# A change to a kernel

A Trainium2 kernel in Tile. Each change is traced through the code before it is run; then its result is given, and at the end why.

## The inputs

From the reference program:

~~~python
kernel_name = 'mk_hybrid_d2_jaxref_r8_9a4760'
~~~

The reference program's inputs, by name, type and shape:

~~~text
L0_attn_a_x: float32 [2, 512, 512]
L0_attn_a_Wq_d: float32 [512, 12]
L0_attn_a_bq_d: float32 [12]
L0_attn_a_W_qk: float32 [12, 128]
L0_attn_a_b_qk: float32 [128]
L0_attn_a_Wkv_d: float32 [512, 4]
L0_attn_a_bkv_d: float32 [4]
L0_attn_a_Wv_u: float32 [4, 512]
L0_attn_a_bv_u: float32 [512]
L0_attn_a_Wo: float32 [512, 512]
L0_attn_a_bo: float32 [512]
L0_attn_b_Wq: float32 [4096, 512]
L0_attn_b_Wkr: float32 [512, 512]
L0_attn_b_Wdk: float32 [512, 512]
L0_attn_b_Wupk: float32 [512, 512]
L0_attn_b_Wupv: float32 [1024, 512]
L0_attn_b_Wo: float32 [512, 4096]
L0_ffn_weight: float32 [512, 512]
L0_ffn_bias: float32 [512]
L0_ffn_lora_A: float32 [3, 16, 512]
L0_ffn_lora_B: float32 [3, 512, 16]
L0_ffn_lora_start_indices: int32 [4]
L1_attn_a_wq_a: float32 [192, 512]
L1_attn_a_q_norm_w: float32 [192]
L1_attn_a_wq_b: float32 [6144, 192]
L1_attn_a_wkv_a: float32 [128, 512]
L1_attn_a_kv_norm_w: float32 [64]
L1_attn_a_wkv_b: float32 [8192, 64]
L1_attn_a_wo: float32 [512, 4096]
L1_attn_b_qkv_w: float32 [512, 1536]
L1_attn_b_qkv_b: float32 [1536]
L1_attn_b_out_w: float32 [512, 512]
L1_attn_b_out_b: float32 [512]
L1_ffn_W_base: float32 [512, 512]
L1_ffn_b_base: float32 [512]
L1_ffn_W_router: float32 [8, 512]
L1_ffn_A: float32 [8, 16, 512]
L1_ffn_B: float32 [8, 512, 16]
~~~

## The kernel

This version passes the check below. Parts that the changes do not touch are left out, as marked.

~~~python
from contextlib import ExitStack
import numpy as np
import concourse.bass as bass
import concourse.tile as tile
from concourse import mybir
from concourse._compat import with_exitstack
from concourse.masks import make_identity
F32 = mybir.dt.float32
F32R = mybir.dt.float32r
I32 = mybir.dt.int32
AF = mybir.ActivationFunctionType
ALU = mybir.AluOpType
AX = mybir.AxisListType
B, S, D = 2, 512, 512
P = 128
NT = S // P
KC = D // P
NTILES = B * NT
H = 32
class Block:
# ... lines 21 to 31 left out
        self.held = None
# ... lines 33 to 66 left out
    def load(self, src, shape, tag, bufs=None, dtype=F32, pool=None):
# ... lines 68 to 110 left out
            self.tc.tile_pool(name="held", bufs=1, space=bass.MemoryType.PSUM)
        )
        self.held = psum.tile([P, 8, 512], F32, tag="held", name="held")
# ... lines 114 to 116 left out
        self.held = None
# ... lines 118 to 120 left out
    def sm(self, width, tag, bufs=None):
# ... lines 122 to 137 left out
    def centred(self, t, bias=None, known=None):
# ... lines 139 to 141 left out
        self.latest = nc.vector.tensor_scalar(
# ... lines 143 to 155 left out
        at = self.PLACE[t % NT] if back else t % NT
# ... lines 157 to 170 left out
    def add_to_x(self, t, ps):
        self.latest = self.nc.vector.tensor_tensor(self.x[t], ps, self.x[t], ALU.add).ins
# ... lines 173 to 177 left out
    def exponents(self, q, keys, probs):
        nc = self.nc
        total = self.sm(NT, "total")
        for qt in range(NT):
# ... lines 182 to 184 left out
            for i in range(4):
                at = self.PLACE[qt] * P + 32 * i
                a, b = (lo + 32 * i, hi) if qt % 2 else (lo, hi - P + 32 * i + 32)
                nc.tensor.matmul(
                    ps[32 * i : 32 * i + 32, a - lo : b - lo],
                    q[:, at : at + 32],
                    keys[:, a:b],
# ... lines 192 to 261 left out
        for r in range(4):
            for i in range(4):
                self.nc.sync.dma_start(
                    out=blocks[32 * i : 32 * i + 32, :, r], in_=v[32 * r : 32 * r + 32]
                )
    @staticmethod
    def run_ordered(n, lead, order, score, maxima, transposed, values, after, opening, extra):
        scores = iter([(u, j, g) for u in range(n) for j in (0, 3, 1, 2) for g in (0, 2, 1, 3)])
        for i in range(lead):
            score(*next(scores))
        for u in range(-1, n):
            left = [(j, g) for j in range(NT) for g in (1, 3, 0, 2)] if u >= 0 else []
            for step in order if u >= 0 else opening:
                if step == "S":
                    at = next(scores, None)
                    if at:
                        score(*at)
                elif step == "X":
                    extra()
                elif step == "T" and left:
                    transposed(u, *left.pop(0))
                elif step == "M" and u + 1 < n:
                    maxima(u + 1)
                elif step == "|" and u > 0:
                    after(u - 1)
            if u >= 0:
                values(u)
        after(n - 1)
    @staticmethod
    def in_order(n, order, do):
        steps = [(s[0], int(s[1]), int(s[2]), int(s[3:])) if s != "|" else s for s in order.split()]
        for p in range(-3, n + 3):
            for step in steps:
                if step == "|":
                    if p > -3:
                        do(p, step)
                elif 0 <= p + step[3] < n:
                    do(p + step[3], *step[:3])
def attn_latent_small(k, a):
    nc, tc = k.nc, k.tc
    with ExitStack() as ctx:
        lp = ctx.enter_context(tc.tile_pool(name="a", bufs=2))
        one = lambda shape, tag, dtype=F32: lp.tile(shape, dtype, tag=tag, name=tag, bufs=1)
        wqd = k.load(a["a_wqd"], [P, KC, P], "w3", 6)
        wkvd = k.load(a["a_wkvd"], [P, KC, P], "w3", 6)
        wqk = k.load(a["a_wqk"], [P, 8, P], "w8", 5)
        bqd = k.load(a["a_bqd"], [P, 1], "a_bqd", 1, pool=lp)
        bkvc = k.load(a["a_bkvc"], [P, 1], "a_bkvc", 1, pool=lp)
        low = k.load(a["c_low"], [P, 4], "c_low", 1, pool=lp)
        k.load_x(1)
        wvT = k.load(a["a_wvT"], [P, KC, 4], "a_wvT", 1, pool=lp)
        own = k.load(a["c_own"], [P, KC, H], "c_own", 1, pool=lp)
        bvu = k.load(a["a_bvu"], [P, KC], "a_bvu", 1, pool=lp)
        wo = k.load(a["a_wo"], [P, KC, D], "w8", 5)
        bo = k.load_row(a["a_bo"], D, "bias")
        HIGH, LOW = 4, 17
        rest = one([P, P], "rest", F32R)
        unit = one([P, P], "unit", F32R)
        nm = [one([P, NT, P], f"nm{i}") for i in range(2)]
        keys = [one([P, S], f"keys{b}", F32R) for b in range(B)]
        qs = [one([P, 8, S], f"qs{b}", F32R) for b in range(B)]
        vals = [one([P, NT, 4, 32], f"vals{b}") for b in range(B)]
        folded = one([P, D], "folded")
        def fills():
            nc.gpsimd.tensor_scalar(rest, k.ident, low[:, 1:2], 1.0, ALU.mult, ALU.mult)
            nc.gpsimd.memset(nm[0], 0.0)
            nc.gpsimd.tensor_copy(unit, k.ident)
            for t in (nm[1], *vals):
                nc.gpsimd.memset(t, 0.0)
        def chained(ps, pairs):
            for i, (lhsT, rhs) in enumerate(pairs):
                nc.tensor.matmul(ps, lhsT, rhs, start=(i == 0), stop=(i == len(pairs) - 1))
                yield 1
        def halved(engine, out, full, at, tag="high"):
            top = lp.tile(list(out.shape), F32R, tag=tag, name="high", bufs=1 if tag != "high" else None)
            engine.tensor_scalar(top, full, low[:, at : at + 1], 1.0, ALU.mult, ALU.mult)
            return engine.tensor_tensor(out, full, top.bitcast(F32), ALU.add).ins
        fulls, cqs = {}, {}
        def latents(b):
            ps = k.turn()
# ... lines 342 to 348 stand in the diff
            full = one([P, S], "full")
            nc.vector.tensor_scalar(full, ps, bqd, 0.5, ALU.add, ALU.mult)
            cqs[b] = one([P, S], "cq", F32R)
            halved(nc.gpsimd if b else nc.vector, cqs[b], full, 2)
        def head(b, t):
            ps = k.turn()
            nc.tensor.matmul(ps, wqks[:, t], cqs[b], start=True, stop=True)
            if (b, t) == (0, 0):
                top = lp.tile([P, S], F32R, tag="high", name="high")
                nc.scalar.copy(top, ps)
                yield 1
                k.correct(ps, rest, top)
# ... lines 361 to 367 stand in the diff
        def latent_values(b):
            tp = k.turn()
            for t in range(NT):
                nc.tensor.transpose(tp[:, bass.ts(t, P)], fulls[b][:, bass.ts(t, P)], k.ident)
            part = tp.rearrange("p (t d) -> p t d", t=NT)[:, :, 0:5]
            for i in range(4):
                to = vals[b][:, :, i, 5 * i : 5 * i + 5]
                k.latest = nc.vector.tensor_copy(to, part).ins
            yield 1
        normal = {}
        def centre(*ts, bias=None):
            for t in ts:
                normal[t] = k.centred(t, bias and bias(), known.pop(t, None))
            yield 0
        def put(t, back=False):
# ... lines 383 to 389 stand in the diff
                wvT.unsqueeze(2).broadcast_to([P, KC, H, 4]),
                ALU.mult,
            )
            yield 0
            ps = k.turn()
            yield from chained(
                ps, [(wv_diag[:, c].rearrange("p h d -> p (h d)"), wo[:, c]) for c in range(KC)]
            )
            nc.scalar.copy(folded, ps)
        added = []
        def fold_bias():
            bv_rep = one([P, KC, P], "wv_diag")
            nc.vector.tensor_copy(bv_rep, bvu.unsqueeze(2).broadcast_to([P, KC, P]))
            yield 0
            ps = k.turn()
            yield from chained(ps, [(bv_rep[:, c], wo[:, c]) for c in range(KC)])
            bias = one([P, D], "bias_all")
            nc.vector.tensor_tensor(bias, ps, bo, ALU.add)
            added.append(bias)
        def add(t):
            with tc.issue_after(k.pooled):
                k.add_bias(t, added[0])
            yield 1
        quartets = [(b, half, i) for b in range(B) for half in range(2) for i in range(4)]
        last = len(quartets) - 1
        qm, probs, raws, ctxs = {}, {}, {}, {}
        rows = [slice(32 * g, 32 * g + 32) for g in range(4)]
        turns = {"S": 0, "T": 0}
        banks = {"S": (0, 1, 2), "T": (3, 4, 5)}
        of_values, other = 6, (7,)
        def own_bank(kind):
            turns[kind] = (turns[kind] + 1) % 3
            return k.held[:, banks[kind][turns[kind]]]
        def score(u, qt, g):
            b, half, i = quartets[u]
            ps = own_bank("S")
            nc.tensor.matmul(
                ps,
                qs[b][rows[g], 4 * half + i, bass.ts(qt, P)],
                keys[b][rows[g]],
                start=True,
                stop=True,
            )
            at = 32 * g + HIGH
            k.latest = nc.vector.tensor_reduce(
                nm[u % 2][:, qt, at : at + 1], ps, AX.X, ALU.max, negate=True
            ).ins
        def split(u):
            every = nm[u % 2].rearrange("p t (g e) -> p t g e", g=4)
            top = lp.tile([P, NT, 4], F32R, tag="top", name="top")
            nc.gpsimd.tensor_copy(top, every[:, :, :, HIGH])
            k.pooled = nc.gpsimd.tensor_tensor(
                every[:, :, :, LOW], every[:, :, :, HIGH], top.bitcast(F32), ALU.subtract
            ).ins
        def maxima(u, apart=False):
            b, half, i = quartets[u]
            tp = k.turn() if apart else own_bank("S")
            for qt in range(NT):
                nc.tensor.transpose(tp[:, bass.ts(qt, P)], nm[u % 2][:, qt], k.ident)
            k.correct(tp, unit, qs[b][:, 4 * half + i])
            t = lp.tile([P, S], F32R, tag="qm", name="qm")
            nc.scalar.copy(t, tp)
            qm[u] = t
        def transposed(u, kc, g):
            b, half, i = quartets[u]
            if (u, kc) not in probs:
                odd = kc % 2
                probs[u, kc] = lp.tile([P, 4, S], F32, tag="pT", name="pt") if odd else k.other()
            ps = own_bank("T")
            nc.tensor.matmul(
                ps, keys[b][rows[g], bass.ts(kc, P)], qm[u][rows[g]], start=True, stop=True
            )
            nc.scalar.activation(probs[u, kc][:, g], ps, AF.Exp)
        def values(u, kc, lo=0, hi=S):
            b, half, i = quartets[u]
            acc = k.held[:, of_values]
            pt = probs[u, kc]
            for g in range(4):
                nc.tensor.matmul(
                    acc[rows[g], lo:hi],
                    vals[b][:, kc, i],
                    pt[:, g, lo:hi],
                    start=(i == 0 and kc == 0),
                    stop=(i == 3 and kc == NT - 1),
                )
            if hi < S:
                return
            probs.pop((u, kc))
# ... lines 478 to 484 stand in the diff
            tp = k.turn()
            for qt in range(NT):
                nc.tensor.transpose(tp[:, bass.ts(qt, P)], raw[:, bass.ts(qt, P)], k.ident)
            part = tp.rearrange("p (n s) -> p n s", s=32)[:, :, 0:20].rearrange(
                "p n (i e) -> p n i e", e=5
            )
            inv = k.sm(64, "inv_all", 2).rearrange("p (t g) -> p t g", t=16)
            nc.vector.reciprocal(inv, part[:, :, :, 4])
            if half == 0:
                ctxs[b] = one([P, 2, 16, 4, 4], "ctx")
            nc.vector.tensor_tensor(
                ctxs[b][:, half],
                part[:, :, :, 0:4],
                inv.unsqueeze(3).broadcast_to([P, 16, 4, 4]),
                ALU.mult,
            )
            yield 1
        def project(u):
            b = quartets[u][0]
            view = ctxs[b].rearrange("p e (t g) i d -> p t e (g i d)", g=4)
            flat = one([P, NT, P], "wv_diag")
            nc.gpsimd.tensor_copy(flat.rearrange("p t (e f) -> p t e f", e=2), view)
            yield 1
            tp = k.turn()
            for t in range(NT):
                nc.tensor.transpose(tp[:, bass.ts(t, P)], flat[:, t], k.ident)
            ctxT = one([P, S], "ctxT")
            nc.scalar.copy(ctxT, tp)
            yield 1
            for t in range(NT):
                ps = k.turn()
                nc.tensor.matmul(ps, ctxT[:, bass.ts(t, P)], folded, start=True, stop=True)
                k.add_to_x(b * NT + t, ps)
                yield 1
        blocks = []
        def begin():
            with tc.issue_after(k.latest):
                blocks.append(AdaptedBlock(k, a))
            yield 0
        def adapt(m):
            for b in range(B):
                fill(2, k.ring[-1])
                blocks[0].adapt(m, b)
                yield 1
        def keep():
            blocks[0].keep()
            yield 0
        def product(t):
            block, ps = blocks[0], k.turn()
            yield from chained(
                ps, [(k.xT[0][:, c, bass.ts(t, P)], block.adapted[0][:, c]) for c in range(KC)]
            )
            k.add_to_x(t, ps)
        def following(u):
            b, half, i = quartets[u]
            if half == 0:
                return [divide(u)]
            if b == 1:
                return [divide(u)] + tail() + [project(u)]
            bias = lambda: blocks[0].bias
            pairs = []
            for t in (0, 2):
                pairs += [centre(t, t + 1, bias=bias), adapt(t), adapt(t + 1), put(t), put(t + 1)]
            return (
                [divide(u), begin(), project(u)]
                + pairs
                + [keep()]
                + [product(0), product(1), centre(0, 1), product(2), product(3)]
                + [put(0, True), put(1, True), centre(2, 3)]
            )
        def tail():
            return [put(2, True), put(3, True)]
        scores = iter(
            [(u, qt, p) for u in range(len(quartets)) for qt in range(NT) for p in range(2)]
        )
        def next_scores():
            at = next(scores, None)
            if at:
                u, qt, p = at
                for g in (2 * p, 2 * p + 1):
                    score(u, qt, g)
                if (qt, p) == (NT - 1, 1):
                    split(u)
        def run(pieces):
            for piece in pieces:
                for _ in piece:
                    pass
        def fill(n, bank):
            for _ in range(n):
                nc.tensor.matmul(k.held[:, bank], unit, keys[0], start=True, stop=True)
        def slices(cost):
            if not extra:
                fill(3, k.ring[-1])
            with tc.issue_after(first):
                while extra and cost > 0:
                    done = next(extra[0], None)
                    if done is None:
                        extra.pop(0)
                    else:
                        cost -= done
        k.ring = k.EVERY
        with tc.manual_schedule(engines={mybir.EngineType.PE, mybir.EngineType.DVE}):
            k.warm(30)
            ahead = [k.statistics(t) for t in range(3)]
            centred = [k.centred(t, known=ahead[t]) for t in range(2)]
            ahead.append(k.statistics(3))
            for t in range(NT):
                if t == 2:
                    centred += [k.centred(i, known=ahead[i]) for i in (2, 3)]
                k.place(t, centred[t], k.turn)
                k.warm(10 if t % 2 else 5)
            with tc.issue_after(k.root):
                fills()
                k.masks()
            k.ring = (3, 4, 5, 7)
            wqks = k.w.tile([P, 8, P], F32R, tag="w8", name="wqks", bufs=5)
            top = k.w.tile([P, 8, P], F32R, tag="w8", name="high", bufs=5)
            nc.vector.tensor_scalar(top, wqk, low[:, 3:4], 1.0, ALU.mult, ALU.mult)
            nc.vector.tensor_tensor(wqks, wqk, top.bitcast(F32), ALU.add)
            known = {t: k.statistics(t) for t in range(NT, NTILES - 1)}
            run([queries(0)])
            known[NTILES - 1] = k.statistics(NTILES - 1)
            run([latents(0)])
            first = k.latest
            for _ in head(0, 0):
                k.warm(5)
# ... lines 611 to 620 stand in the diff
            for n in range(12):
                next_scores()
                slices(1)
                fill(2, of_values)
                if n == 7:
                    with tc.issue_after(k.latest):
                        adapter_coefficients(k, a)
                if n == 8:
                    maxima(0)
            run(extra)
            extra = later
            k.ring = other
            for u in range(len(quartets)):
                if u == last:
# ... lines 635 to 641 stand in the diff
                        moved = True
                    for g in (2, 3) if step % 2 == 0 else (0, 1):
                        transposed(u, step // 2, g)
                    if step == 6 and not light and u < last:
                        maxima(u + 1)
                        moved = True
                    if second:
                        values(*second.pop(), S // 2, S)
                    if step % 2 == 0 and len(behind) > 1:
                        at = behind.pop(0)
                        ends = (quartets[at[0]][2], at[1]) in ((0, 0), (3, NT - 1))
                        if light and step < 6 and not ends:
                            values(*at, 0, S // 2)
                            second.append(at)
                        else:
                            values(*at)
                        if u == last:
                            slices(1)
                    else:
                        slices(2 if u == last else 1)
                    if step % 2:
                        behind.append((u, step // 2))
            k.ring = (0, 1, 2, 3, 4, 5, 7)
            for at in behind:
                values(*at)
            run(extra)
        k.ring = k.EVERY
        return blocks[0]
def adapter_coefficients(k, a):
    nc = k.nc
    k.coef = k.const.tile([P, 1], F32, tag="coef", name="coef")
    starts = k.load_row(a["f0_starts"], 4, "f0_starts", dtype=I32)
    rows = k.load(a["c_lora"], [P, 4], "c_lora", 1)
    startf = k.sm(4, "startf", 1)
    nc.vector.tensor_copy(startf, starts)
    c = k.sm(4, "le", 1)
    nc.vector.tensor_scalar(c, startf, rows[:, 3:4], None, ALU.is_le)
    r = k.sm(3, "rank", 1)
    both = k.sm(2, "adapter", 1)
    nc.vector.tensor_tensor(both, c[:, 1:3], c[:, 2:4], ALU.mult)
    nc.vector.tensor_tensor(r[:, 0:2], c[:, 1:3], both, ALU.subtract)
    nc.vector.tensor_copy(r[:, 2:3], both[:, 1:2])
    nc.vector.tensor_tensor(r, r, rows[:, 0:3], ALU.mult)
    nc.vector.tensor_reduce(k.coef, r, AX.X, ALU.add)
class AdaptedBlock:
    R = 48
    def __init__(self, k, a):
        self.k = k
        self.w = k.load(a["f0_w"], [P, KC, D], "w8", 5)
        self.la = k.load(a["f0_a"], [P, D], "w3", 6)
        self.lb = k.load(a["f0_b"], [P, D], "w3", 6)
        self.bias = k.load_row(a["f0_bias"], D, "bias")
        k.nc.vector.tensor_scalar(self.la, self.la, k.coef, None, ALU.mult)
        self.adapted = self.buffers()
    def buffers(self):
        return [
            self.k.w.tile([P, KC, D], F32, tag="w8", name="adapted", bufs=5) for b in range(B)
        ]
    def keep(self):
        k = self.k
        self.kept = [
            k.dram.tile([P, KC, D], F32, tag=f"kept{b}", name=f"kept{b}") for b in range(B)
        ]
        for b in range(B):
            k.nc.gpsimd.dma_start(out=self.kept[b], in_=self.adapted[b])
    def again(self, bias):
        k = self.k
        self.adapted = self.buffers()
        for b in range(B):
            k.nc.sync.dma_start(out=self.adapted[b], in_=self.kept[b])
        self.bias = k.load_row(bias, D, "bias")
    def adapt(self, m, b):
        k, nc = self.k, self.k.nc
        own = slice(64 * b, 64 * b + self.R)
        ps = k.turn()
        nc.tensor.matmul(ps, self.la[own, bass.ts(m, P)], self.lb[own], start=True, stop=True)
        nc.vector.tensor_tensor(self.adapted[b][:, m], ps, self.w[:, m], ALU.add)
    def product(self, b, t):
        k = self.k
        ps = k.turn()
# ... lines 722 to 746 left out
        self.k, self.sums, self.apart, self.of = k, sums, apart, {}
        self.held = [
            k.w.tile([P, 3, D // 2], F32, tag="w3", name="wo_sum", bufs=6) for i in range(2)
        ]
# ... lines 751 to 768 left out
        self.of[key] = {
            1: pair(b11), 2: pair(b21), 3: pair(b22), 4: pair(t4), 5: pair(t1), 6: t2, 7: pair(t3)
        }
# ... lines 772 to 786 left out
        after = n in (5, 6)
# ... lines 788 to 801 left out
def attn_gqa(k, a, bound, block):
    nc, tc = k.nc, k.tc
    G, J = 8, 4
    with ExitStack() as ctx:
        lp = ctx.enter_context(tc.tile_pool(name="b", bufs=2))
        one = lambda shape, tag: lp.tile(shape, F32, tag=tag, name=tag, bufs=1)
        wdk = k.load(a["b_wdk"], [P, KC, D], "w8", 5)
        tables = {}
        for n in ("cosq", "sinq", "cosk", "sink"):
            tables[n] = one([P, S], n)
# ... lines 812 to 824 left out
        def latents(b, m):
            if m == 0:
                ckvT[b] = one([P, KC, S], "ckvT")
            ps = k.turn()
            k.chain(ps, [(wdk[:, c, bass.ts(m, P)], k.xT[b][:, c]) for c in range(KC)])
            nc.scalar.copy(ckvT[b][:, m], ps)
# ... lines 831 to 837 left out
        keys, vals = {}, {}
        def prepare_keys(m):
# ... lines 840 to 854 left out
            keys[m] = kt
        def prepare_values(m):
# ... lines 857 to 865 left out
            latest[m] = vt
        def spread_values(m):
            vals[m] = lp.tile([P, S // 32, P], F32, tag="vals", name="vals", bufs=1)
            k.spread(latest.pop(m), vals[m])
        latest, qs, ctxs = {}, {}, {}
        turned = one([P, J * k.WIDE], "turned")
        tokens = lambda b, c, n: k.xT[b][:, 2 * c : 2 * c + 2, bass.ts(n, S // 2)]
        heads = lambda m, i, r, c: w[m]["wq"][:, 2 * c : 2 * c + 2, bass.ts(2 * i + r, P)]
        ends = [s.rearrange("p c s -> p (c s)")[:, k.TRIANGLE :] for s in k.spare]
        xs = [one([P, 2, S // 2], f"x_sum{i}") for i in range(3)]
# ... lines 876 to 883 left out
        def weight_sums(m, i):
# ... lines 885 to 887 left out
            a11, a12, a21, a22 = (heads(m, i, r, c) for r in range(2) for c in range(2))
# ... lines 889 to 897 left out
        def queries(m, i, part):
            b = groups[m][1]
            a11, a12, diff, a22, both, less, last = ws[m, i]
            x = lambda c, n: tokens(b, c, n)
            add = lambda out, ps, sb: nc.vector.tensor_tensor(out, ps, sb, ALU.add)
            copies = ends[0][:, :S]
            if part == 0:
                ps = k.turn()
                product(ps[:, first], a11, x(0, 0))
                product(ps[:, second], both, xs[0])
                nc.scalar.copy(copies, ps)
            elif part == 1:
                q0, q1 = qs[m, 2 * i], qs[m, 2 * i + 1] = [
                    lp.tile([P, S], F32, tag="q", name="q", bufs=3) for r in range(2)
                ]
                ps = k.turn()
                product(ps[:, first], less, xs[1])
                product(ps[:, second], diff, xs[2])
                add(q0[:, second], ps[:, first], copies[:, first])
                add(q1[:, first], ps[:, second], q0[:, second])
                for out, of in ((q0[:, second], q0[:, second]), (q1[:, second], q1[:, first])):
                    nc.gpsimd.tensor_tensor(out, of, copies[:, second], ALU.add)
            else:
                pair = q0, q1 = qs[m, 2 * i], qs[m, 2 * i + 1]
                ps = k.turn()
                product(ps[:, first], a12, x(1, 0))
                product(ps[:, second], a22, xs[3])
                add(q0[:, first], ps[:, first], copies[:, first])
                add(q1[:, first], ps[:, second], q1[:, first])
                ps = k.turn()
                product(ps[:, first], last, x(1, 1))
                add(q0[:, second], ps[:, first], q0[:, second])
                for q in pair:
                    t2 = k.work.tile([P, S], F32, tag="xn", name="t2")
                    sin = tables["sinq"]
                    nc.vector.tensor_tensor(t2[0:64], q[64:128], sin[64:128], ALU.mult)
                    nc.vector.tensor_tensor(t2[64:128], q[0:64], sin[0:64], ALU.mult)
                    mul = nc.gpsimd if m else nc.vector
                    mul.tensor_tensor(q, q, tables["cosq"], ALU.mult)
                    k.pooled = nc.gpsimd.tensor_tensor(q, q, t2, ALU.add).ins
        def softmax(m, j):
            probs = k.other().rearrange("p t s -> p (t s)")
            k.normalise(probs, k.exponents(qs.pop((m, j)), keys[m], probs), range(NT))
            return probs
        def values(m):
# ... lines 943 to 945 left out
            c = ctxs[m] = lp.tile([P, J, S], F32, tag="ctxT", name="ctxT", bufs=1)
# ... lines 947 to 967 left out
        def beside(m, j):
# ... lines 969 to 980 left out
            if m == G - 1 and j < 2:
                latents(1, 2 * j)
                latents(1, 2 * j + 1)
# ... lines 984 to 1021 left out
        with tc.manual_schedule(engines={mybir.EngineType.PE}):
# ... lines 1023 to 1025 left out
            def put(pair):
                for t, xn in pair:
                    k.place(t, xn, k.turn)
            pair = centre(0)
            latents(0, 0)
            with tc.issue_after(k.root):
                weight_sums(0, 0)
            latents(0, 1)
            latents(0, 2)
            put(pair)
            pair = centre(1)
            latents(0, 3)
# ... lines 1038 to 1041 left out
            put(pair)
            for part in range(3):
                queries(0, 0, part)
# ... lines 1045 to 1047 left out
            for n in range(len(units) + J):
                m, i = divmod((n + 2) // 2, 2)
                more = m < len(groups)
                if more:
                    queries(m, i, 2 * (n % 2))
                if n < len(units):
                    probs[n] = softmax(*units[n])
                if more and n % 2 == 0:
                    queries(m, i, 1)
# ... lines 1057 to 1063 left out
def attn_mla(k, a):
# ... lines 1065 to 1068 left out
    with ExitStack() as ctx:
        lp = ctx.enter_context(tc.tile_pool(name="m", bufs=2))
        one = lambda shape, tag: lp.tile(shape, F32, tag=tag, name=tag, bufs=1)
        wa = k.load(a["m_wa"], [P, KC, QL + KL + 64], "w8", 5)
        cosq, sinq = one([P, S], "cosq"), one([P, S], "sinq")
# ... lines 1074 to 1088 left out
        lat0 = [one([P, S], f"lat0_{b}") for b in range(B)]
        lat1 = [one([P, S], f"lat1_{b}") for b in range(B)]
        kT = [one([P, S], f"kT{b}") for b in range(B)]
        vals = [one([P, S // 32, KL], f"vals{b}") for b in range(B)]
# ... lines 1093 to 1179 left out
        def fold_values(grp, heads):
            if heads[0] == 0:
                ms[grp] = lp.tile([P, J, D], F32, tag="fold", name="fold", bufs=1)
            for j in heads:
# ... lines 1184 to 1192 left out
        def queries(u):
            grp, b, h = u
            v = ws[grp][h // J]
            j = slice(h % J, h % J + 2)
            cols = lambda t: t.rearrange("p j c -> p (j c)")
            lat, pe = k.turn(), k.turn()
            nc.tensor.matmul(lat, cols(v["lat"][:, j]), lat0[b], start=True, stop=False)
            nc.tensor.matmul(pe, cols(v["pe"][:, j]), lat0[b], start=True, stop=False)
            for ps, half in ((lat, slice(0, 64)), (pe, slice(64, 128))):
                nc.tensor.matmul(
                    ps, cols(v["rest"][half, j]), lat1[b][half], start=False, stop=True
                )
            pes[u] = pe
            for e in range(2):
                q = qs[grp, b, h + e] = lp.tile([P, S], F32, tag="q", name="q", bufs=4)
                nc.scalar.mul(q[0:64], lat[64 * e : 64 * e + 64], scale)
        def rotate(u, add=nc.gpsimd):
# ... lines 1210 to 1215 left out
            def rest():
                add.tensor_tensor(t2, t2, sinq, ALU.mult)
                for e in range(2):
                    half = slice(64 * e, 64 * e + 64)
                    k.pooled = add.tensor_tensor(
                        qs[grp, b, h + e][64:128], t1[half], t2[half], ALU.add
# ... lines 1222 to 1227 left out
        def values(grp, b):
# ... lines 1229 to 1240 left out
            c = ctxs[grp, b] = lp.tile([P, J, S], F32, tag="ctxT", name="ctxT", bufs=1)
# ... lines 1242 to 1254 left out
        def beside(m, h):
# ... lines 1256 to 1261 left out
            if last and h == 0:
                rows.extend(k.centred(t) for t in range(2))
            if last and h == 1:
                for t in range(2):
                    k.place(t, rows[t], k.turn)
                rows.extend(k.centred(t) for t in range(2, NT))
# ... lines 1268 to 1287 left out
        def opening():
# ... lines 1289 to 1313 left out
            queries(units[0])
            rotate(units[0], nc.vector)()
            transposed(1, LAST[0])
            for n in range(E):
                pair = n % 2 == 0
                if pair:
                    queries(units[n + 2])
# ... lines 1321 to 1343 left out
        with tc.manual_schedule(engines=engines):
            for n in range(E, len(units) + E):
                m, h = divmod(n, E)
                pair = n % 2 == 0 and n + 2 < len(units)
                if pair:
                    queries(units[n + 2])
# ... lines 1350 to 1463 left out
        k, bias = self.k, self.bias()
# ... lines 1465 to 1491 left out
        self.k.layernorm(t, self.k.turn, bias=self.added)
# ... lines 1493 to 1515 left out
class CausalBound:
# ... lines 1517 to 1523 left out
        self.row = k.w.tile([P, D], F32, tag="bias", name="bound", bufs=1)
# ... lines 1525 to 1535 left out
    def sum(self):
# ... lines 1537 to 1539 left out
        norm = k.sm(H, f"bound{len(self.norms)}", 1)[:1]
        k.nc.vector.tensor_reduce(
            norm, ps[:1].rearrange("p (h d) -> p h d", h=H), AX.X, ALU.add
# ... lines 1543 to 1555 left out
class HeadRooms:
    SPARE = 16
    def __init__(self, k, a, pool):
        self.k = k
        one = lambda shape, tag: pool.tile(shape, F32, tag=tag, name=tag, bufs=1)
        self.column = k.load(a["c_spare"], [P, 1], "c_spare", 1)
        self.q = one([P, 8, S], "qs")
        self.kk = one([P, 8, S], "ks")
        self.v = one([P, NT * H * 17 + 32], "vs")
        self.nm = [one([P, NT, P], f"nm{i}") for i in range(2)]
# ... lines 1566 to 1572 left out
def attn_mha(k, a, exact, rooms, experts):
# ... lines 1574 to 1578 left out
    with ExitStack() as ctx:
        lp = ctx.enter_context(tc.tile_pool(name="h", bufs=2))
# ... lines 1581 to 1590 left out
        v_of = lambda kc, head: v[:, (kc * H + head) * 17 : (kc * H + head) * 17 + 32]
# ... lines 1592 to 1596 left out
        def rotated(b, i, tt):
# ... lines 1598 to 1609 left out
            if tt % 2:
                half = slice(tt - 1, tt + 1)
                for n in range(8):
                    at = 32 * (n % 4)
                    nc.sync.dma_start(
                        out=every[i][at : at + 16, n // 4, half],
                        in_=fulls[i][16 * n : 16 * n + 16, half],
# ... lines 1617 to 1633 left out
        def values(b, t):
            ps = k.turn()
            k.chain(ps, [(k.xT[b][:, c, bass.ts(t, P)], wv[:, c]) for c in range(KC)])
            nc.vector.tensor_tensor(
                v[:, t * H * 17 : (t + 1) * H * 17].rearrange("p (h d) -> p h d", d=17)[:, :, 0:16],
# ... lines 1639 to 1642 left out
        def core(b, causal):
# ... lines 1644 to 1724 left out
                raws[u] = lp.tile([P, S], F32, tag="raw", name="raw")
# ... lines 1726 to 1747 left out
            ctxT = k.other()
            for c in range(T):
# ... lines 1750 to 1755 left out
                copy(ctxT[:, c], tp)
            for t in range(NT):
                ps = k.turn()
                k.chain(ps, [(ctxT[:, i, bass.ts(t, P)], wo[:, i]) for i in range(T)])
# ... lines 1760 to 1767 left out
def kernel_body(ctx: ExitStack, tc: tile.TileContext, a: dict, out: bass.AP):
# ... lines 1769 to 1776 left out
    with k.tc.tile_pool(name="f1", bufs=2) as own:
        experts = Experts(k, a, own)
        with k.tc.tile_pool(name="heads", bufs=1) as pool:
# ... lines 1780 to 1789 left out
def _constants():
# ... lines 1791 to 1793 left out
    c["c_own"] = (
        np.arange(H)[None, None, :] == (np.arange(KC)[None, :, None] * 8 + p[:, None, None] // 16)
    ).astype(f)
    at = p % 32
# ... lines 1798 to 1820 left out
    at = p % 64 // 32 * 16 + p % 16
# ... lines 1822 to 1833 left out
def _layout(i):
# ... lines 1835 to 1863 left out
    heads = lambda w, n: w.reshape(n, w.shape[0] // n, w.shape[1])
    groups = lambda w: w.transpose(0, 2, 1).reshape(8, KC, P, -1).transpose(0, 2, 1, 3)
    o["b_wdk"] = _kmajor(i["L0_attn_b_Wdk"].T)
    o["b_wq"] = groups(heads(i["L0_attn_b_Wq"], 8))
    wkr, wupk = heads(i["L0_attn_b_Wkr"], 8), heads(i["L0_attn_b_Wupk"], 8)
# ... lines 1869 to 1871 left out
    o["b_wupv"] = groups(heads(i["L0_attn_b_Wupv"], 8))
# ... lines 1873 to 1920 left out
~~~

## The check

Each version is built for the chip and then run in the instruction-level simulator with its race detector on. The run must end, and the outputs must be finite and agree with the reference within bounds. A version can fail by a data race, a semaphore race, a deadlock, NaN or inf, wrong values, a read of memory that it has not written, or a refusal by the build. The simulator fills memory that was never written with NaN and refuses most reads of bytes that still belong to an earlier tile. Tile gives a tile its slot at its first write; tiles of one tag take their slots in the order in which the code first writes them, while other ready work may be reordered; a deadlock over slots is found when the kernel is built.

## Change 1, to the kernel above

~~~diff
--- before.py
+++ after.py
@@ -342,7 +342,7 @@
             yield from chained(ps, [(wkvd[:, c], k.xT[b][:, c]) for c in range(KC)])
             full = fulls[b] = one([P, S], "full")
             nc.vector.tensor_scalar(full, ps, bkvc, None, ALU.add)
-            k.latest = halved(nc.gpsimd if b else nc.vector, keys[b], full, 0, "wv_diag")
+            k.latest = halved(nc.gpsimd if b else nc.vector, keys[b], full, 0, "high" if b else "wv_diag")
         def queries(b):
             ps = k.turn()
             yield from chained(ps, [(wqd[:, c], k.xT[b][:, c]) for c in range(KC)])
@@ -361,7 +361,7 @@
                 nc.scalar.copy(qs[b][:, t], ps)
                 yield 0
                 return
-            full = one([P, S], "wv_diag")
+            full = one([P, S], "ctxT" if t % 2 else "wv_diag")
             nc.scalar.copy(full, ps)
             halved(nc.gpsimd, qs[b][:, t], full, 1)
             yield 1
@@ -383,7 +383,7 @@
             k.place(t, normal.pop(t), k.turn, back)
             yield 1
         def fold():
-            wv_diag = one([P, KC, H, 4], "wv_diag")
+            wv_diag = one([P, KC, H, 4], "ctxT")
             nc.vector.tensor_tensor(
                 wv_diag,
                 own.unsqueeze(3).broadcast_to([P, KC, H, 4]),
@@ -478,7 +478,8 @@
             if i == 3 and kc == NT - 1:
                 raws[u] = one([P, S], "raw")
                 nc.scalar.copy(raws[u], acc)
-                extra.extend(following(u))
+                at = len(extra) if half else 1
+                extra[at:at] = following(u)
         def divide(u):
             b, half, i = quartets[u]
             raw = raws.pop(u)
@@ -611,10 +612,11 @@
             fill(2, of_values)
         extra = [centre(NT, NT + 1), head(0, 1), head(0, 2), head(0, 3), put(NT), put(NT + 1)]
         extra += [centre(NT + 2, NT + 3), latent_values(0), head(0, 4), put(NT + 2)]
-        extra += [put(NT + 3), head(0, 5), head(0, 6), head(0, 7)]
+        extra += [put(NT + 3)]
+        others = [head(0, t) for t in range(5, 8)]
         heads = [head(1, t) for t in range(8)]
         adds = [add(t) for t in range(NTILES)]
-        later = [queries(1), latents(1), *heads[:4], latent_values(1)]
+        later = [*others, queries(1), latents(1), *heads[:4], latent_values(1)]
         later += [fold_bias(), *heads[4:], fold(), *adds]
         behind, second = [], []
         with tc.manual_schedule(engines={mybir.EngineType.PE}):
@@ -635,7 +637,7 @@
                     k.ring = (0, 1, 2, 7)
                 moved = False
                 for step in range(8):
-                    light = not extra or extra[0] in heads + adds
+                    light = not extra or extra[0] in others + heads + adds
                     next_scores()
                     if step == 7 and not moved and u < last:
                         maxima(u + 1, light)
~~~

### Trace

1. The hunks, in order.
 - `latents`: the `halved` temporary of `keys[b]` takes tag "high" for b=1, and stays "wv_diag" for b=0.
 - `head`: `full` takes tag "ctxT" for odd t, "wv_diag" for even t.
 - `fold`: its `wv_diag` tile takes tag "ctxT".
 - `values`: `following(u)` goes in at index 1 of `extra` for half 0, at the end for half 1.
 - The opening list loses `head(0, 5..7)`, which become `others` at the front of `later`.
 - `light` also accepts `others`.

2. Sizes. `full` is [P, 512] F32, 2048 bytes per partition. Fold's tile is 4·32·4 = 512 elements, 2048 bytes. "ctxT" in `project` is [P, S], 2048 bytes. "high" already holds [P, S] F32R with the pool's 2 slots, and `halved` passes `bufs=None` for "high" as before. No tag grows. Engines are unchanged: ACT writes `full` from PSUM, GpSimd reads it in SBUF, and GpSimd never gets the PSUM operand.

3. Can a one-slot tag be taken while an older tile still has a reader later in the code? In "ctxT" the order is head(0,1), (0,3), (0,5), (0,7), head(1,1), (1,3), (1,5), (1,7), fold, project(7), project(15). Each head writes and reads `full` before `yield 1`. Fold's tile lives across yields, but `slices` advances only `extra[0]` until it returns None, so no other generator touches the tag in between. The same holds for `bv_rep` in "wv_diag" and for `flat`/`ctxT` in `project`. An insertion at index 1 never displaces the running generator. If `extra` were empty, `extra[1:1] =` would simply append. These suspicions close.

4. Other one-slot tiles crossed by the moved heads: `cqs[b] = one([P, S], "cq", F32R)`. `head(0, 5..7)` reads `cqs[0]`; if `queries(1)` came first, its write would wait for later reads. `later = [*others, queries(1), ...]` keeps the heads first. `fulls[0]` shares "full" with `queries(1)`; its reader `latent_values(0)` stays in the opening list, and `run(extra)` finishes that list before `extra = later`.

5. Is `qs[0][:, 5]` written before its first score? `next_scores` makes 8 calls per u, 12 of them before the main loop. So main step 4 of u begins score(u+2), and score(5) begins at u=3 step 4. Slice costs: an even step with `len(behind) > 1` runs values and no slice unless u is last. In u=0, `behind` reaches 2 before step 4, so slices run at steps 0, 1, 2, 3, 5, 7: six. Each later u gives four, at its odd steps. Before u=3 step 4, 6+4+4+2 = 16 units are spent. `head(0, t)` with t>0 costs 1, so all three are traced in the first three slices. Score(5), (6) and (7) find them written.

6. Cumulative costs of `later`: others 3, queries(1) 7, latents(1) 11, four heads 15, latent_values(1) 16, fold_bias 20. Score(8) starts at u=6 step 4, after 6+20+2 = 28 units, and needs `keys[1]` and head(1,0), reached by 12. Values(8) starts later than `vals[1]` at 16. Closed.

7. Where do the dividers land? Values lag: (u,2) runs at step 0 of u+1 and (u,3) at step 2. So `raws[3]` is written at u=4 step 2, after 6+12+1 = 19 units. `extra[0]` is then fold_bias (17 to 20). divide(3) goes behind it and costs unit 21. Heads then end at 25, fold at 29, adds at 37.

8. "raw" has one slot. `raws[7]` is written at u=8 step 2, after 6+28+1 = 35 units; its write needs divide(3)'s transposes, which are on PE's ordered stream. They were traced at 21, so the later accumulation work does not wait on a transpose behind it. Had divide(3) been appended, it would have come at 37, past 35, and PE could have waited on itself; the insertion removes that.

9. divide(7) is appended after the adds: unit 38. begin costs 0, and project(7) costs 1+1+4, units 39 to 44. `raws[11]` is written at u=12 step 2, after 35+16 = 51 units, so divide(7) precedes it.

10. "ctx" also has one slot, and divide(11) now jumps the queue. Could it write `ctxs[1]` before `project(7)` reads `ctxs[0]`? At 51 units project(7) has been over since 44. The pair items are adapt(0) 46, adapt(1) 48, puts 50, adapt(2) 52; `extra[0]` is adapt(2), and divide(11) follows it. The read `nc.gpsimd.tensor_copy(flat..., view)` comes first in the code. divide(3) and divide(7) both fill the halves of `ctxs[0]`, and divide(3), traced first, allocates it. divide(15) likewise follows divide(11).

11. The end. `raws[15]` is written after the loop, in `for at in behind`. divide(11) was traced long before, during u=12 or 13, although the longer list may not drain during the last u. `following(15)` is appended: divide(15), the two puts, project(15). They follow the products and `put(0/1, True)`, then centre(2, 3) fills `normal` for the tail. Order is kept.

12. Bank 7 and `light`. With `k.ring = other` every turn is bank 7, and `maxima(u + 1, True)` takes it too. A generator holding a partial sum there would be destroyed, since a `start=True` matmul overwrites it and clears the bank's bits (the Trainium skill, PSUM). `light` is true only for heads and adds. A head copies `ps` before its `yield 1`, so `others` are safe. `light` is recomputed each step, so a fold or product in progress gives False and an S bank. divide is in no list, giving False as well. Split values only change halves inside one step pair; `second` is popped the next step, and starts and ends are excluded.

13. The opening now has cost 9 (three heads, two puts, latent_values, head(0,4), two puts) for 12 slices. Later iterations meet an empty `extra` and call `fill(3, k.ring[-1])`, bank 7. `unit` and `keys[0]` are written by then. Nothing in the list is left with an open sum in bank 7; Tile orders the write against pending reads. Each later user of bank 7 starts with a fresh start or transpose. No number depends on the fill.

14. "high" for latents(1): GpSimd writes and reads it back to back; two slots rotate in code order. The two are on the same partitions, and Tile supplies the semaphores. "w8": wqk, wo, wqks, high, then `f0_w` and two adapted tiles from begin, which comes after every head and fold. The last-u branch sets the ring to (0, 1, 2, 7), free of values' bank 6.

15. No fault was found. The riskiest access is divide(11)'s early write of the single "ctx" slot; the count of 44 against 51 closes it. The tightest margin is raw(7), 21 against 35, now wide. The arithmetic on values is unchanged, so the forecast is a pass.

Verdict before the run: it passes the check (chance of passing: 87 in 100).

### Result

The version passed the check. It also gave the right result on a Trainium2 chip.

## Why change 1 passed

A near version deadlocked:

~~~text
DeadlockException: Deadlock detected!
Tile w3_2902 (needed by I-2903, InstDMACopy from kernel.py::69) is waiting for a slot of tag 'w3' (without tag= or offset=, a tile's tag is its name) of pool 'w' (bufs=6); all of that tag's slots are held by w3_1520, w3_1522, w3_2351, w3_2353, w3_2615, w3_2617.
Tile bound_3554 (needed by I-3555, InstDMACopy from kernel.py::1526) is waiting for a slot of tag 'bias' of pool 'w' (bufs=1); all of that tag's slots are held by bias_1524.
Tile raw_1421 (needed by I-1422, InstTensorCopy from kernel.py::480) is waiting for a slot of tag 'raw' (without tag= or offset=, a tile's tag is its name) of pool 'a' (bufs=1); all of that tag's slots are held by raw_982.
[cut]
~~~

From that version to this one:

~~~diff
--- before.py
+++ after.py
@@ -479,5 +479,6 @@
                 raws[u] = one([P, S], "raw")
                 nc.scalar.copy(raws[u], acc)
-                extra.extend(following(u))
+                at = len(extra) if half else 1
+                extra[at:at] = following(u)
         def divide(u):
             b, half, i = quartets[u]
~~~

"raw" has one slot: `raws[u] = one([P, S], "raw")`. `raws[3]` keeps it until the transposes of `divide(3)`, which stand on PE's ordered stream. `raws[7]` is written at u=8 step 2, after 6 + 28 + 1 = 35 slice units.

With `at = len(extra) if half else 1`, `divide(3)` goes behind the running `fold_bias` and is traced at unit 21, so the slot can be freed in time. Index 1 also leaves `fold_bias`, with its sum open, to finish first.

The near version used `extra.extend(following(u))`. `divide(3)` then came after the rest of `later`, including the eight adds, at unit 37, u=8 step 5. The copy into `raws[7]` waits for the slot. Ahead of that divide on PE, the first `values(8, 0)` matmul at step 4 must overwrite bank 6, which the copy still has to read, so it waits for the copy. That closes the cycle.

The message shows `raw_1421` waiting on `raw_982`, at an InstTensorCopy. That these are `raws[7]` and `raws[3]` is likely, since the message names no quartet. The w3 and bias waits are likely consequences. The deciding rule comes from the code (one slot, `manual_schedule` of PE) and the message; the near version gave no program for a chip.

The trace in hindsight. The forecast was right. Step 8 decided it: the reader of `raws[3]` at 21 against the write of `raws[7]` at 35, and 37 if appended. Recounting gives the same numbers, as it does for 44 against 51 in step 10.

Step 12 is false where it says "`light` is true only for heads and adds": `not extra` and `others` also make it true; with `extra` empty, no generator is suspended over bank 7.

Step 15 calls divide(11)'s "ctx" write the riskiest access; the near version failed at "raw" instead. Step 15 is false where it calls raw(7), 21 against 35, the tightest margin: that is 14 units, while its own 44 against 51 for "ctx" is 7. The pass settles the doubts over "ctx", bank 7 and "w8" for the simulator, and the right result was also seen on the chip.

To carry over. When generators are queued for later issue on an ordered engine, count the units until the reader of each one-slot tile is traced, and compare with the point where the next tile of that tag is written and its source bank reused.
